# Interleaving the first half's forward and inverse transform blocks, splitting the first layer norm's batch 0 into two pieces, and reordering the tail of the inverse transform

A Trainium2 kernel in raw Bass, reviewed for correctness before it was run.

## The reference

~~~python
import numpy as np
import jax
import jax.numpy as jnp
def _softmax(x, axis=-1):
    return jax.nn.softmax(x, axis=axis)
def _gelu(x):
    return jax.nn.gelu(x, approximate=True)
def _silu(x):
    return jax.nn.silu(x)
def _sigmoid(x):
    return jax.nn.sigmoid(x)
def _layernorm(x, axis=-1, eps=1e-05):
    m = jnp.mean(x, axis=axis, keepdims=True)
    v = jnp.var(x, axis=axis, keepdims=True)
    return (x - m) / jnp.sqrt(v + eps)
def _scatter_add(tgt, idx, src, axis=0):
    return tgt.at[idx].add(src)
def _segment_sum(src, seg, n):
    return jax.ops.segment_sum(src, seg, n)
kernel_name = 'mk_seq_postln_d2_jaxref_r8_37ae21'
def setup_inputs(seed: int=0):
    np.random.seed(seed)
    _w = jnp.asarray
    def _L0_attn_setup():
        import jax, jax.numpy as jnp
        import numpy as np
        key = jax.random.key(seed)
        kx, kt = jax.random.split(key)
        b, n, d = (4, 512, 128)
        x = jax.random.normal(kx, (b, n, d), dtype=jnp.float32)
        t = jax.random.normal(kt, (n, d), dtype=jnp.float32)
        return {'x': x, 't': t}
    _L0_attn_in = _L0_attn_setup()
    def _L0_ffn_setup():
        import jax, jax.numpy as jnp
        import numpy as np
        B, T, C, H, E, K = (4, 128, 128, 128, 8, 2)
        def _swiglu(x):
            a, b = jnp.split(x, 2, axis=-1)
            return jax.nn.silu(a) * b
        key = jax.random.key(seed)
        ks = jax.random.split(key, 6)
        s = 0.02
        x = jax.random.normal(ks[0], (B, T, C), jnp.float32)
        w_shared_in = jax.random.normal(ks[1], (C, 2 * H), jnp.float32) * s
        w_shared_out = jax.random.normal(ks[2], (H, C), jnp.float32) * s
        w1_shared = jax.random.normal(ks[3], (C, 2 * H), jnp.float32) * s
        w2 = jax.random.normal(ks[4], (E, H, C), jnp.float32) * s
        w_gate = jax.random.normal(ks[5], (C, E), jnp.float32) * s
        gate_bias = jnp.zeros((E,), jnp.float32)
        return {'x': x, 'w_shared_in': w_shared_in, 'w_shared_out': w_shared_out, 'w1_shared': w1_shared, 'w2': w2, 'w_gate': w_gate, 'gate_bias': gate_bias}
    _L0_ffn_in = _L0_ffn_setup()
    def _L1_attn_setup():
        import jax, jax.numpy as jnp
        import numpy as np
        key = jax.random.key(seed)
        k1, k2, k3, k4, k5 = jax.random.split(key, 5)
        B, L, D = (4, 512, 128)
        return {'x': jax.random.normal(k1, (B, L, D), dtype=jnp.float32), 'phazor': jax.random.normal(k2, (D, 2), dtype=jnp.float32), 'phazor_init': jax.random.normal(k3, (D, 2), dtype=jnp.float32), 'last_conv_re': jax.random.normal(k4, (D,), dtype=jnp.float32), 'last_conv_im': jax.random.normal(k5, (D,), dtype=jnp.float32)}
    _L1_attn_in = _L1_attn_setup()
    def _L1_ffn_setup():
        import jax, jax.numpy as jnp
        import numpy as np
        B, T, C, H, E, K = (4, 128, 128, 128, 8, 2)
        def _swiglu(x):
            a, b = jnp.split(x, 2, axis=-1)
            return jax.nn.silu(a) * b
        key = jax.random.key(seed)
        ks = jax.random.split(key, 6)
        s = 0.02
        x = jax.random.normal(ks[0], (B, T, C), jnp.float32)
        w_shared_in = jax.random.normal(ks[1], (C, 2 * H), jnp.float32) * s
        w_shared_out = jax.random.normal(ks[2], (H, C), jnp.float32) * s
        w1_shared = jax.random.normal(ks[3], (C, 2 * H), jnp.float32) * s
        w2 = jax.random.normal(ks[4], (E, H, C), jnp.float32) * s
        w_gate = jax.random.normal(ks[5], (C, E), jnp.float32) * s
        gate_bias = jnp.zeros((E,), jnp.float32)
        return {'x': x, 'w_shared_in': w_shared_in, 'w_shared_out': w_shared_out, 'w1_shared': w1_shared, 'w2': w2, 'w_gate': w_gate, 'gate_bias': gate_bias}
    _L1_ffn_in = _L1_ffn_setup()
    _d = {'L0_attn_x': _L0_attn_in['x'], 'L0_attn_t': _L0_attn_in['t'], 'L0_ffn_w_shared_in': _L0_ffn_in['w_shared_in'], 'L0_ffn_w_shared_out': _L0_ffn_in['w_shared_out'], 'L0_ffn_w1_shared': _L0_ffn_in['w1_shared'], 'L0_ffn_w2': _L0_ffn_in['w2'], 'L0_ffn_w_gate': _L0_ffn_in['w_gate'], 'L0_ffn_gate_bias': _L0_ffn_in['gate_bias'], 'L1_attn_phazor': _L1_attn_in['phazor'], 'L1_attn_phazor_init': _L1_attn_in['phazor_init'], 'L1_attn_last_conv_re': _L1_attn_in['last_conv_re'], 'L1_attn_last_conv_im': _L1_attn_in['last_conv_im'], 'L1_ffn_w_shared_in': _L1_ffn_in['w_shared_in'], 'L1_ffn_w_shared_out': _L1_ffn_in['w_shared_out'], 'L1_ffn_w1_shared': _L1_ffn_in['w1_shared'], 'L1_ffn_w2': _L1_ffn_in['w2'], 'L1_ffn_w_gate': _L1_ffn_in['w_gate'], 'L1_ffn_gate_bias': _L1_ffn_in['gate_bias']}
    _x0 = _d['L0_attn_x']
    _d['L0_attn_x'] = jax.random.normal(jax.random.fold_in(jax.random.key(seed), 1), (4, 1024, 128), dtype=_x0.dtype)
    del _x0
    return _d
def reference(L0_attn_x, L0_attn_t, L0_ffn_w_shared_in, L0_ffn_w_shared_out, L0_ffn_w1_shared, L0_ffn_w2, L0_ffn_w_gate, L0_ffn_gate_bias, L1_attn_phazor, L1_attn_phazor_init, L1_attn_last_conv_re, L1_attn_last_conv_im, L1_ffn_w_shared_in, L1_ffn_w_shared_out, L1_ffn_w1_shared, L1_ffn_w2, L1_ffn_w_gate, L1_ffn_gate_bias):
    def _L0_attn_ref(x, t):
        import jax, jax.numpy as jnp
        import numpy as np
        b, n, d = x.shape
        L = 2 * n
        xf = jnp.fft.rfft(x.astype(jnp.float32), n=L, axis=1)
        tf = jnp.fft.rfft(t.astype(jnp.float32), n=L, axis=0)
        y = jnp.fft.irfft(xf * tf[None], n=L, axis=1)[:, :n, :]
        return y.astype(x.dtype)
    def _L0_ffn_ref(x, w_shared_in, w_shared_out, w1_shared, w2, w_gate, gate_bias):
        import jax, jax.numpy as jnp
        import numpy as np
        B, T, C, H, E, K = (4, 128, 128, 128, 8, 2)
        def _swiglu(x):
            a, b = jnp.split(x, 2, axis=-1)
            return jax.nn.silu(a) * b
        Bx, Tx, Cx = x.shape
        S = Bx * Tx
        fx = x.reshape(S, Cx)
        shared_out = _swiglu(fx @ w_shared_in) @ w_shared_out
        logits = fx @ w_gate + gate_bias
        probs = jax.nn.softmax(logits, axis=-1)
        top_val, top_idx = jax.lax.top_k(probs, K)
        wdense = jnp.zeros((S, E), probs.dtype).at[jnp.arange(S)[:, None], top_idx].add(top_val)
        hid = _swiglu(fx @ w1_shared)
        routed_out = jnp.zeros_like(shared_out)
        for e in range(E):
            routed_out = routed_out + wdense[:, e:e + 1] * (hid @ w2[e])
        return (shared_out + routed_out).reshape(Bx, Tx, Cx)
    def _L1_attn_ref(x, phazor, phazor_init, last_conv_re, last_conv_im):
        import jax, jax.numpy as jnp
        import numpy as np
        B, L, D = x.shape
        in_dtype = x.dtype
        x = x.astype(jnp.float32)
        ph = jax.lax.complex(phazor[:, 0], phazor[:, 1])
        ph_init = jax.lax.complex(phazor_init[:, 0], phazor_init[:, 1])
        last_conv = jax.lax.complex(last_conv_re, last_conv_im)
        mag = jnp.abs(ph)
        ph = ph / mag * jnp.exp(-mag)
        t = jnp.arange(L)[:, None]
        prog = ph[None, :] ** t
        filt = prog * ph_init[None, :]
        filt_fft = jnp.fft.fft(filt, n=2 * L, axis=0)
        x_fft = jnp.fft.fft(x, n=2 * L, axis=1)
        conv = jnp.fft.ifft(filt_fft[None, :, :] * x_fft, axis=1)[:, :L, :]
        conv_with_past = conv + last_conv[None, None, :] * prog[None, :, :] * ph[None, None, :]
        return conv_with_past.real.astype(in_dtype)
    def _L1_ffn_ref(x, w_shared_in, w_shared_out, w1_shared, w2, w_gate, gate_bias):
        import jax, jax.numpy as jnp
        import numpy as np
        B, T, C, H, E, K = (4, 128, 128, 128, 8, 2)
        def _swiglu(x):
            a, b = jnp.split(x, 2, axis=-1)
            return jax.nn.silu(a) * b
        Bx, Tx, Cx = x.shape
        S = Bx * Tx
        fx = x.reshape(S, Cx)
        shared_out = _swiglu(fx @ w_shared_in) @ w_shared_out
        logits = fx @ w_gate + gate_bias
        probs = jax.nn.softmax(logits, axis=-1)
        top_val, top_idx = jax.lax.top_k(probs, K)
        wdense = jnp.zeros((S, E), probs.dtype).at[jnp.arange(S)[:, None], top_idx].add(top_val)
        hid = _swiglu(fx @ w1_shared)
        routed_out = jnp.zeros_like(shared_out)
        for e in range(E):
            routed_out = routed_out + wdense[:, e:e + 1] * (hid @ w2[e])
        return (shared_out + routed_out).reshape(Bx, Tx, Cx)
    x = L0_attn_x
    x = _layernorm(x + _L0_attn_ref(x, L0_attn_t), axis=-1)
    x = _layernorm(x + _L0_ffn_ref(x, L0_ffn_w_shared_in, L0_ffn_w_shared_out, L0_ffn_w1_shared, L0_ffn_w2, L0_ffn_w_gate, L0_ffn_gate_bias), axis=-1)
    x = _layernorm(x + _L1_attn_ref(x, L1_attn_phazor, L1_attn_phazor_init, L1_attn_last_conv_re, L1_attn_last_conv_im), axis=-1)
    x = _layernorm(x + _L1_ffn_ref(x, L1_ffn_w_shared_in, L1_ffn_w_shared_out, L1_ffn_w1_shared, L1_ffn_w2, L1_ffn_w_gate, L1_ffn_gate_bias), axis=-1)
    return x
_drawn_inputs = setup_inputs
def setup_inputs(seed=0):
    import zlib
    import numpy as np
    out = dict(_drawn_inputs(seed))
    spreads = {'L0_ffn_gate_bias': (0.0, 0.8), 'L1_ffn_gate_bias': (0.0, 0.8)}
    factors = {'L0_ffn_w_shared_in': 8.0,
     'L0_ffn_w_shared_out': 8.0,
     'L0_ffn_w1_shared': 8.0,
     'L0_ffn_w2': 8.0,
     'L0_ffn_w_gate': 8.0,
     'L1_attn_last_conv_re': 7.005,
     'L1_attn_last_conv_im': 7.283,
     'L1_ffn_w_shared_in': 8.0,
     'L1_ffn_w_shared_out': 8.0,
     'L1_ffn_w1_shared': 8.0,
     'L1_ffn_w2': 8.0,
     'L1_ffn_w_gate': 8.0}
    for name, (base, spread) in spreads.items():
        noise = np.random.default_rng([zlib.crc32(name.encode()), seed]).standard_normal(out[name].shape)
        drawn = base * np.exp(spread * noise) if base else spread * noise
        out[name] = jnp.asarray(drawn.astype(out[name].dtype))
    for name, factor in factors.items():
        out[name] = (out[name] * factor).astype(out[name].dtype)
    return out
~~~

## The kernel before

This version passed the check below.

Parts that the change does not touch are left out, as marked.

~~~python
import numpy as np
import concourse.bass as bass
from concourse import mybir
from contextlib import ExitStack
F32 = mybir.dt.float32
ALU = mybir.AluOpType
ACT = mybir.ActivationFunctionType
AX = mybir.AxisListType
ADD, SUB, MUL = ALU.add, ALU.subtract, ALU.mult
P = 128
BATCH, TIME = 4, 1024
TAPS = 512
CHUNKS = TIME // P
WIDE = BATCH * P
HALF = WIDE // 2
GROUP = 512
TILES = GROUP // P
EXPERTS = 8
HALF_EXPERTS = EXPERTS // 2
EPS = 1e-5
FFT = 1536
BLOCKS = 6
ORDER = [3, 1, 5, 2, 4, 0]
ROOT = float(np.sqrt(3.0) / 2)
ROOT_P = float(1.0 / np.sqrt(P))
GROUPS = 2 * BATCH
UNITS = 2 * GROUPS
ROUTES = 2 * BATCH
NT = 2 * TILES
LAST = UNITS - 1
PARTS = 2
PART_TILES = TILES // PARTS
LOGITS = NT * EXPERTS
STRIP = 32
STRIPS = P // STRIP
STRIP_TOKENS = NT * P // STRIPS
DOUBLINGS = 10
SMALL_TABLES = 3
# ... lines 39 to 67 left out
def constants():
    return {
        "fwd": np.ascontiguousarray(forward_matrices().transpose(2, 0, 1, 3)),
        "inv": np.ascontiguousarray(inverse_matrices().transpose(2, 0, 1, 3)),
        "ident": np.eye(P, dtype=np.float32),
        "centre": (np.eye(P) - 1.0 / P).astype(np.float32),
        "rank": np.tile(np.arange(EXPERTS, 0, -1, dtype=np.float32), (P, 1, 1)),
    }
FWD = ["d06", "d24", "s15", "H", "re3", "V3", "d15", "A", "D", "B", "C", "re1", "re5", "V1", "V5",
       "E", "F", "G", "Em", "Ep", "Fm", "Fp", "V2", "V4", "re2", "re4", "k0", "k6"]
T_DVE = ["delta", "re3", "V3", "A", "C", "re1", "re5", "V1", "V5", "Em", "Ep", "Fm", "Fp", "re2", "re4",
         "k0", "k6"]
INV = ["a", "rm", "cc", "sm", "aR", "t2", "r", "g", "v", "uu", "p", "m", "gv", "s", "um",
       "e", "o", "ep", "t1", "q", "y3", "y0", "y6", "f", "qr", "qm", "w", "y1", "y5", "y7", "y2", "y4"]
U_READY = {1: "V1", 5: "V5", 3: "V3", 2: "re2", 4: "re4", 0: "k6"}
ROUTES_OF = [(0, 1), (2,), (3,), (4,), (5,), (6,), (7,)]
ROUTE_OF = {batch: r for r, batches in enumerate(ROUTES_OF) for batch in batches}
GATE_STEPS = 16
def gate_steps(r):
    return GATE_STEPS * r + (2 if r else 0)
PAIRS = [(0, 6), (2, 2), (1, 4), (3, 4)]
T_READY = {1: "V1", 5: "V5", 3: "V3", 2: "re2", 4: "re4", 0: "k6"}
def after(steps, name):
    return steps.index(name) + 1
TURNS = [(kind, 0, i) for kind in "fi" for i in range(BLOCKS)] + [(turn[0], 1, int(turn[1])) for turn in (
    "f0", "f1", "f2", "f3", "i0", "f4", "i1", "f5", "i2", "i3", "i4", "i5")]
ROUTE_SLOT = {1: 1, 3: 2, 5: 3, 7: 4, 9: 5, 11: 6}
TURN_SLOT = {3: (6, 7)}
NEXT_TURN = {2: (4, 5)}
def channel_turns():
    order = [(1, 0), (1, 1), (1, 2), (1, 3)]
    for n in range(UNITS):
        for k in NEXT_TURN.get(n, ()):
            order.append((1, k))
        if 0 <= n - 2 < GROUPS:
            order.append((2, n - 2))
        if 0 <= n - 4 < GROUPS:
            order.append((3, n - 4))
# ... lines 106 to 108 left out
CH_TURN = {key: i for i, key in enumerate(channel_turns())}
def build(nc, d, out):
    ctx = ExitStack()
    with ctx:
        def sb(name, shape, dt=F32):
            return ctx.enter_context(nc.sbuf_tensor(name, shape, dt))
        def sem(name):
            return ctx.enter_context(nc.semaphore(name))
        xy = sb("xy", [P, CHUNKS, WIDE])
        y_all = xy[:].rearrange("p n (b c) -> p n b c", b=BATCH)
        def home(n, first=0, count=TILES):
            at = n % 2 * TILES + first
            return y_all[:, at:at + count, n % GROUPS // 2, :]
# ... lines 122 to 180 left out
        ps = [ctx.enter_context(nc.psum_tensor(f"ps{i}", [P, GROUP], F32)) for i in range(8)]
# ... lines 182 to 193 left out
        gates = nc.dram_tensor("gates", (ROUTES, 2 * EXPERTS * TILES, P), F32).ap()
# ... lines 195 to 216 left out
        squared, pool_ve, pool_rs, normed = sem("squared"), sem("pool_ve"), sem("pool_rs"), sem("normed")
        driven, scanned, turned, subbed = sem("driven"), sem("scanned"), sem("turned"), sem("subbed")
        z_ready, z_added = sem("z_ready"), sem("z_added")
        squared3, pool_ve3, pool_rs3, normed3 = sem("squared3"), sem("pool_ve3"), sem("pool_rs3"), sem("normed3")
        stored = sem("stored")
        x_dram = d["L0_attn_x"].rearrange("b (n p) c -> p n b c", p=P)
        out_dram = out.rearrange("b (g n p) c -> p b g n c", p=P, g=2)
        T_KEPT = 2 * (BLOCKS - 1) + 1
        def spectra_after(half, i):
            return 2 * ((BLOCKS - 1) * half + i + 1)
        def x_turn(n):
            return CH_TURN[(1, n) if n < GROUPS else (3, n - GROUPS)] + 1
        LN1_STEPS = NT + 6
        SMALL_STEPS = 2 + 4 * (DOUBLINGS - 1) + 6 * SMALL_TABLES
        TABLES = DOUBLINGS - SMALL_TABLES
        block = ctx.enter_context(nc.Block())
        @block.sync
        def _(sp):
            sp.dma_start(t_in, d["L0_attn_t"].rearrange("(n p) c -> p n c", p=P)).then_inc(t_loaded, 16)
            for half in range(2):
                b = 2 * half
                for i, (n, step) in enumerate(PAIRS):
                    sp.dma_start(y_all[:, n:n + step + 1:step, b], x_dram[:, n:n + step + 1:step, b]).then_inc(
                        x_loaded[half][i], 16)
                if half == 0:
# ... lines 242 to 255 left out
            def write_gates(r):
                sp.wait_ge(gate_copied, r + 1)
                batches = ROUTES_OF[r]
                target = gates[batches[0]:batches[-1] + 1].rearrange("r a c -> (r a) c")
                sp.dma_start(target, gateT[r % 2][0:len(batches) * NT * EXPERTS]).then_inc(gate_written[r % 2], 16)
            def spread_part(n, r, g, part):
                first_row = (2 * g + part) * HALF_EXPERTS * TILES
# ... lines 263 to 293 left out
            for part in range(PARTS):
                sp.wait_ge(normed, LAST + part + 1)
                at = part * PART_TILES
                sp.dma_start(out_dram[:, BATCH - 1, 1, at:at + PART_TILES], home(LAST, at, PART_TILES)).then_inc(stored, 16)
            sp.wait_ge(stored, 16 * (GROUPS - 1 + PARTS))
        @block.tensor
        def _(pe):
# ... lines 301 to 444 left out
            def slot(n):
# ... lines 446 to 471 left out
                else:
                    experts(n, between)
            def half1_block(kind, i):
                transform_block(TURNS.index((kind, 1, i)))
            def keep_running(count):
                for _ in range(count):
                    mm(to_ch[:, 0:HALF], idle_rows[:, 0:P], idle_rows, start=True, stop=True)
# ... lines 479 to 486 left out
                transform_block(turn)
            filter_block(3)
            pe.wait_ge(fwd_loaded[2], 16)
            filter_block(4)
            filter_block(5)
            for turn in range(3, 6):
                transform_block(turn)
            pe.wait_ge(inv_loaded, 16)
            for turn in range(6, 13):
                transform_block(turn)
            pe.wait_ge(const_loaded, 16 * 3)
            pe.wait_ge(weights_loaded[0], 16 * (5 + STRIPS))
            for count in (16, 20, 24, 28, 32):
                pe.wait_ge(dve_inv[0], count)
                keep_running(3)
            for count in (NT, LN1_STEPS, LN1_STEPS + NT):
                pe.wait_ge(dve_ln1, count)
                keep_running(3)
            channels(1, 0)
            channels(1, 1)
            half1_block("f", 1)
            logits(0)
            channels(1, 2)
            half1_block("f", 2)
            turn_logits(0)
            channels(1, 3)
            half1_block("f", 3)
            logits(1)
            hidden_shared(0)
            turn_logits(1)
            half1_block("i", 0)
            half1_block("f", 4)
            hidden_routed(0)
            half1_block("i", 1)
            half1_block("f", 5)
            turn_gates(0)
            half1_block("i", 2)
            hidden_shared(1)
            half1_block("i", 3)
            half1_block("i", 4)
            hidden_routed(1)
# ... lines 528 to 532 left out
        def _(act):
            run = nc.scalar.activation
            act.dma_start(fwd[:, 1:4:2], d["fwd"][:, 1:4:2]).then_inc(fwd_loaded[0], 16)
            for b in (1, 3):
                for i, (n, step) in enumerate(PAIRS):
                    act.dma_start(y_all[:, n:n + step + 1:step, b], x_dram[:, n:n + step + 1:step, b]).then_inc(
                        x_loaded[b // 2][i], 16)
            act.dma_start(ident[:], d["ident"]).then_inc(const_loaded, 16)
            act.dma_start(centre[:], d["centre"]).then_inc(const_loaded, 16)
            act.dma_start(rank[:], d["rank"]).then_inc(const_loaded, 16)
            def keep_filter(i):
# ... lines 544 to 548 left out
                at = 3 * k + 1
                run(t_spec[:, at:at + 2], t_ps[i % 2][:, 0:2 * P].rearrange("p (a c) -> p a c", a=2), ACT.Copy).then_inc(t_kept, 1)
                run(t_spec[:, at + 2], t_ps[i % 2][:, 0:P], ACT.Copy).then_inc(t_kept, 1)
            def keep_inverse(half, i):
                turn = TURNS.index(("i", half, i))
                act.wait_ge(z_block, 6 * half + i + 1)
                for o in range(2):
                    run(u[half][ORDER[i]][o], turn_ps[turn][:, o * HALF:(o + 1) * HALF], ACT.Copy).then_inc(z_kept, 1)
            def centre_weights(l):
                act.wait_ge(weights_loaded[l], 16 * (5 + STRIPS))
                for e in range(1 + EXPERTS):
                    run(junk[e], w_out[l][:, e], ACT.Copy, scale=-1.0 / P, accum_out=w_mean[l][:, e:e + 1]).then_inc(mean_found, 1)
                for e in range(1 + EXPERTS):
                    act.wait_ge(mean_found, l * (1 + EXPERTS) + e + 1)
                    run(w_out[l][:, e], w_out[l][:, e], ACT.Identity, bias=w_mean[l][:, e:e + 1]).then_inc(centred, 1)
            def normalise1(k):
                b, g = k // 2, k % 2
                act.wait_ge(pool_ln1, (b + 1) * 2)
                for t in range(TILES):
                    chunk = g * TILES + t
                    last_ = run(y_all[:, chunk, b, :], y_all[:, chunk, b, :], ACT.Identity,
                                bias=sh1[:, b, chunk:chunk + 1], scale=rs1[:, b, chunk:chunk + 1])
                last_.then_inc(normed1, 1)
            def copy_channels(norm, k):
                turn = CH_TURN[(norm, k)]
                act.wait_ge(ch_ready, turn + 1)
                if norm == 2:
                    if k >= 4:
                        act.wait_ge(driven, 2 * (k - 3))
                    target = x2T[k % 4]
# ... lines 579 to 584 left out
                run(target, to_ch[:], ACT.Copy).then_inc(ch_copied, 1)
            def silu(n, kind):
                act.wait_ge(gate_done, 2 * n + kind + 1)
                if n:
                    act.wait_ge(h_done, 2 * n + kind - 1)
                run(sil[kind], gate_ps[:], ACT.Silu).then_inc(silu_done, 1)
            def keep_logits(r):
                act.wait_ge(logits_done, r + 1)
# ... lines 593 to 595 left out
            def exponentials(r):
                count = len(ROUTES_OF[r])
                act.wait_ge(dve_gate, gate_steps(r) + 2 * count)
                run(expo[:, 0:count * NT], shifted[:, 0:count * NT], ACT.Exp).then_inc(exp_done, 1)
            def copy_gates(r):
                act.wait_ge(gate_turned, r + 1)
# ... lines 602 to 655 left out
            def factor_products():
                act.wait_ge(tab_sums, 2 * TABLES)
                act.wait_ge(dve_inv[1], len(INV))
                run(in_re, cosT[:], ACT.Copy, scale=phazor_init[:, 0:1]).then_inc(act_tab, 1)
                run(factor[0], sinT[:], ACT.Copy, scale=phazor_init[:, 1:2]).then_inc(act_tab, 1)
# ... lines 661 to 690 left out
                    squares3(n - 3)
                for k in TURN_SLOT.get(n, ()):
                    copy_channels(1, k)
                if 0 <= n - 3 < GROUPS:
                    normalise3(n - 3)
            for i in range(BLOCKS):
                keep_filter(i)
            centre_weights(0)
            for i in range(BLOCKS):
                keep_inverse(0, i)
            centre_weights(1)
            normalise1(0)
            normalise1(1)
            copy_channels(1, 0)
            normalise1(2)
            copy_channels(1, 1)
            normalise1(3)
            copy_channels(1, 2)
            keep_logits(0)
            copy_channels(1, 3)
            keep_logits(1)
            keep_inverse(1, 0)
            exponentials(0)
            silu(0, 0)
            table_products(3)
            keep_inverse(1, 1)
# ... lines 717 to 736 left out
        def _(pool):
# ... lines 738 to 742 left out
            for l in range(2):
                nc.gpsimd.memset(w_gate[l][:], 0.0).then_inc(padded, 1)
                nc.gpsimd.memset(bias[l][:], 0.0).then_inc(padded, 1)
            nc.gpsimd.memset(half_neg[:], -0.5).then_inc(set_up, 1)
            nc.gpsimd.memset(eps[:], EPS).then_inc(set_up, 1)
            nc.gpsimd.memset(half_pos[:], 0.5).then_inc(set_up, 1)
            nc.gpsimd.memset(euler[:], float(np.e)).then_inc(set_up, 1)
# ... lines 750 to 752 left out
            def decay():
# ... lines 754 to 758 left out
                pool.wait_ge(pool_col, 2)
                tt(col[:, 3:4], col[:, 2:3], half_pos[:, 0:1], ALU.pow).then_inc(pool_col, 1)
                tt(col[:, 4:5], col[:, 2:3], half_neg[:, 0:1], ALU.pow).then_inc(pool_col, 1)
                pool.wait_ge(pool_col, 4)
                ts_(powers[:, 0, 0:2], phazor[:], col[:, 4:5], None, MUL).then_inc(pool_col, 1)
                ts_(col[:, 5:6], col[:, 3:4], -1.0, None, MUL).then_inc(pool_col, 1)
                pool.wait_ge(pool_col, 6)
                tt(col[:, 6:7], euler[:, 0:1], col[:, 5:6], ALU.pow).then_inc(pool_col, 1)
                pool.wait_ge(pool_col, 7)
            def square_power(j):
# ... lines 769 to 771 left out
                tt(powers[:, j, 3:4], im, im, MUL).then_inc(pool_tab, 1)
                ts_(powers[:, j + 1, 1:2], re, im, 2.0, MUL, MUL).then_inc(pool_tab, 1)
                pool.wait_ge(pool_tab, 2 + 4 * j + 3)
                tt(zr[:, j + 1:j + 2], powers[:, j, 2:3], powers[:, j, 3:4], SUB).then_inc(pool_tab, 1)
            def small_table(j):
                tmp = table_tmp(j)
                n, re, im = 1 << j, zr[:, j:j + 1], zi[:, j:j + 1]
                done = 2 + 4 * (DOUBLINGS - 1) + 6 * j
                pool.wait_ge(pool_tab, done)
                if j == 0:
                    pool.wait_ge(centred, 2 * (1 + EXPERTS))
                ts_(cosT[:, n:2 * n], cosT[:, 0:n], re, None, MUL).then_inc(pool_tab, 1)
                ts_(tmp[0], sinT[:, 0:n], im, None, MUL).then_inc(pool_tab, 1)
                ts_(sinT[:, n:2 * n], cosT[:, 0:n], im, None, MUL).then_inc(pool_tab, 1)
                ts_(tmp[1], sinT[:, 0:n], re, None, MUL).then_inc(pool_tab, 1)
                pool.wait_ge(pool_tab, done + 4)
                tt(cosT[:, n:2 * n], cosT[:, n:2 * n], tmp[0], SUB).then_inc(pool_tab, 1)
                tt(sinT[:, n:2 * n], sinT[:, n:2 * n], tmp[1], ADD).then_inc(pool_tab, 1)
# ... lines 790 to 801 left out
                tt(col[:, 9:10], last[:, 1:2], re, MUL).then_inc(pool_col, 1)
                tt(col[:, 12:13], last[:, 0:1], re, MUL).then_inc(pool_col, 1)
                tt(col[:, 13:14], last[:, 0:1], im, MUL).then_inc(pool_col, 1)
                pool.wait_ge(pool_col, 11)
                tt(col[:, 10:11], col[:, 12:13], col[:, 8:9], SUB).then_inc(pool_col, 1)
                tt(col[:, 11:12], col[:, 13:14], col[:, 9:10], ADD).then_inc(pool_col, 1)
            def product_sums(half, i):
                k, turn = ORDER[i], 6 * half + i
                pool.wait_ge(products, 2 * (turn + 1))
                p0, p1 = prod[turn % 2]
                tt(spec[half][k][0], p0[:, 0:HALF], p0[:, HALF:2 * HALF], SUB).then_inc(spectra, 1)
                tt(spec[half][k][1], p1[:, 0:HALF], p1[:, HALF:2 * HALF], ADD).then_inc(spectra, 1)
            def scale_shift1(b):
                pool.wait_ge(dve_ln1, (b + 1) * LN1_STEPS)
                tt(rs1[:, b], ve1[:, b], half_neg[:], ALU.pow).then_inc(pool_ln1, 1)
                pool.wait_ge(pool_ln1, b * 2 + 1)
                tt(sh1[:, b], nm1[:, b], rs1[:, b], MUL).then_inc(pool_ln1, 1)
            def root(n):
                pool.wait_ge(squared, n + 1)
                tt(ve[n % 2][:], ssq[n % 2][:], eps[:, 0:TILES], ADD).then_inc(pool_ve, 1)
                pool.wait_ge(pool_ve, n + 1)
                if n >= 2:
                    pool.wait_ge(normed, n - 1)
                tt(rs[n % 2][:], ve[n % 2][:], half_neg[:, 0:TILES], ALU.pow).then_inc(pool_rs, 1)
            def last_root(part):
                at = slice(part * TILES // PARTS, (part + 1) * TILES // PARTS)
                pool.wait_ge(squared, LAST + part + 1)
                tt(ve[LAST % 2][:, at], ssq[LAST % 2][:, at], eps[:, at], ADD).then_inc(pool_ve, 1)
                pool.wait_ge(pool_ve, LAST + part + 1)
                if part == 0:
                    pool.wait_ge(normed, LAST - 1)
                tt(rs[LAST % 2][:, at], ve[LAST % 2][:, at], half_neg[:, at], ALU.pow).then_inc(pool_rs, 1)
            def root3(m):
                pool.wait_ge(squared3, m + 1)
                tt(ve3[m % 2][:], ssq3[m % 2][:], eps[:, 0:TILES], ADD).then_inc(pool_ve3, 1)
                pool.wait_ge(pool_ve3, m + 1)
                if m >= 2:
                    pool.wait_ge(normed3, m - 1)
                tt(rs3[m % 2][:], ve3[m % 2][:], half_neg[:, 0:TILES], ALU.pow).then_inc(pool_rs3, 1)
            def drive_state(m):
                lo, hi = m % 2 * GROUP, (m % 2 + 1) * GROUP
# ... lines 843 to 851 left out
                pool.wait_ge(scanned, 2 * m + 2)
                tt(drive[0][m % 2], state[0][:, lo:hi], cosT[:, lo:hi], MUL).then_inc(turned, 1)
                tt(drive[1][m % 2], state[1][:, lo:hi], sinT[:, lo:hi], MUL).then_inc(turned, 1)
                pool.wait_ge(turned, 2 * m + 2)
                if m >= 2:
                    pool.wait_ge(z_ready, m - 1)
                tt(zT[m % 2], drive[0][m % 2], drive[1][m % 2], SUB).then_inc(subbed, 1)
            def slot(n):
                if n:
                    root(n - 1)
                for k in (*NEXT_TURN.get(n + 1, ()), *TURN_SLOT.get(n + 1, ())):
                    if k % 2 == 0:
                        scale_shift1(k // 2)
                if 0 <= n - 2 < GROUPS:
                    drive_state(n - 2)
                if 0 <= n - 3 < GROUPS:
                    root3(n - 3)
                if 0 <= n - 2 < GROUPS:
                    turn_state(n - 2)
                if n == 1:
                    factor_sums()
            decay()
            for j in range(4):
                square_power(j)
            for i in range(BLOCKS - 1):
                product_sums(0, i)
            for j in range(4, DOUBLINGS - 1):
                square_power(j)
            scale_shift1(0)
            scale_shift1(1)
            product_sums(1, 0)
            small_table(0)
            small_table(1)
            product_sums(1, 1)
            small_table(2)
            product_sums(1, 2)
            product_sums(1, 3)
            table_sums(3)
            product_sums(1, 4)
            for j in range(4, DOUBLINGS):
                table_sums(j)
            first_state()
# ... lines 894 to 898 left out
        def _(dve):
            tt, ts_, stt = nc.vector.tensor_tensor, nc.vector.tensor_scalar, nc.vector.scalar_tensor_tensor
            def filter_sums(piece):
                t = [t_in[:, n, :] for n in range(4)]
                A, C, Em, Ep = (t_w[:, i, :] for i in range(4))
                U = [[t_u[:, k, i, :] for i in range(2)] for k in range(BLOCKS)]
                if piece == 0:
                    dve.wait_ge(t_loaded, 16)
                    ts_(t[0][0:1, :], t[0][0:1, :], 1.0, None, ADD).then_inc(dve_t, 1)
                    dve.wait_ge(dve_t, after(T_DVE, "delta"))
                    tt(U[3][0], t[0], t[2], SUB).then_inc(dve_t, 1)
                    tt(U[3][1], t[1], t[3], SUB).then_inc(dve_t, 1)
                if piece == 1:
                    stt(A, t[2], 0.5, t[0], MUL, ADD).then_inc(dve_t, 1)
                    stt(C, t[1], 0.5, t[3], MUL, ADD).then_inc(dve_t, 1)
                    dve.wait_ge(dve_t, after(T_DVE, "A"))
                    stt(U[1][0], t[1], ROOT, A, MUL, ADD).then_inc(dve_t, 1)
                    stt(U[5][0], t[1], -ROOT, A, MUL, ADD).then_inc(dve_t, 1)
                    dve.wait_ge(dve_t, after(T_DVE, "C"))
                    stt(U[1][1], t[2], ROOT, C, MUL, ADD).then_inc(dve_t, 1)
                    stt(U[5][1], t[2], -ROOT, C, MUL, ADD).then_inc(dve_t, 1)
                if piece == 2:
                    tt(Em, t[0], t[3], SUB).then_inc(dve_t, 1)
                    tt(Ep, t[0], t[3], ADD).then_inc(dve_t, 1)
                    tt(U[4][1], t[1], t[2], SUB).then_inc(dve_t, 1)
                    tt(U[2][1], t[1], t[2], ADD).then_inc(dve_t, 1)
                    dve.wait_ge(dve_t, after(T_DVE, "Fp"))
                    stt(U[2][0], U[4][1], 0.5, Em, MUL, ADD).then_inc(dve_t, 1)
                    stt(U[4][0], U[2][1], -0.5, Ep, MUL, ADD).then_inc(dve_t, 1)
                    tt(U[0][0], Ep, U[2][1], ADD).then_inc(dve_t, 1)
                    tt(U[0][1], Em, U[4][1], SUB).then_inc(dve_t, 1)
            def forward_transform(half, piece):
                step = fwd_step[half]
                D, E, Em, Ep, Fm, Fp, d06, d24, s15, d15, A, B, F, G, H, C = work[half]
# ... lines 933 to 936 left out
                def own(name):
                    dve.wait_ge(step, after(FWD, name))
                if piece == 0:
                    have(0)
# ... lines 941 to 973 left out
                if piece == 3:
# ... lines 975 to 977 left out
                    own("Fp")
                    stt(v[2][0], Fm, 0.5, Em, MUL, ADD).then_inc(step, 1)
                    stt(v[4][0], Fp, -0.5, Ep, MUL, ADD).then_inc(step, 1)
                    tt(v[0][0], Ep, Fp, ADD).then_inc(step, 1)
                    tt(v[0][1], Em, Fm, SUB).then_inc(step, 1)
            def multiply_spectra(half, i):
                k, turn = ORDER[i], 6 * half + i
                bank = turn_ps[TURNS.index(("f", half, i))]
                if half == 0:
                    dve.wait_ge(t_kept, 2 * (i + 1) if k else T_KEPT)
                dve.wait_ge(x_block, turn + 1)
                if turn == BLOCKS + 1:
                    dve.wait_ge(z_block, BLOCKS)
                elif turn >= 2:
                    dve.wait_ge(spectra, spectra_after((turn - 2) // BLOCKS, (turn - 2) % BLOCKS))
                x = bank[:].rearrange("p (o b c) -> p o b c", o=2, b=2)
                for which in range(2):
# ... lines 995 to 997 left out
            def inverse_transform(half, part):
# ... lines 999 to 1004 left out
                def own(name):
                    dve.wait_ge(step, after(INV, name))
                if part == 0:
                    dve.wait_ge(z_kept, kept + 6)
# ... lines 1009 to 1012 left out
                    own("cc")
                    tt(aR, a, R3, ADD).then_inc(step, 1)
                    tt(t2, cc, S3, SUB).then_inc(step, 1)
                    stt(r, cc, 0.5, S3, MUL, ADD).then_inc(step, 1)
                    stt(g_, a, 0.5, R3, MUL, SUB).then_inc(step, 1)
                if part == 1:
                    dve.wait_ge(z_kept, kept + 10)
# ... lines 1020 to 1024 left out
                    tt(gv, g_, v, ADD).then_inc(step, 1)
                    stt(s_, rm, ROOT, uu, MUL, ADD).then_inc(step, 1)
                    stt(um, rm, -ROOT, uu, MUL, ADD).then_inc(step, 1)
                if part == 2:
                    dve.wait_ge(z_kept, kept + 12)
                    own("um")
                    tt(e, R0, R6, ADD).then_inc(step, 1)
                    tt(o, R0, R6, SUB).then_inc(step, 1)
                    own("e")
                    tt(ep, e, p, ADD).then_inc(step, 1)
                    own("o")
                    tt(t1, o, m, SUB).then_inc(step, 1)
                    stt(q, m, 0.5, o, MUL, ADD).then_inc(step, 1)
                    own("t1")
                    tt(y[3], t1, t2, ADD).then_inc(step, 1)
                    tt(y[0], ep, aR, ADD).then_inc(step, 1)
                    tt(y[6], ep, aR, SUB).then_inc(step, 1)
                    stt(f, p, -0.5, e, MUL, ADD).then_inc(step, 1)
                if part == 3:
                    own("y3")
                    tt(qr, q, r, ADD).then_inc(step, 1)
                    tt(qm, q, r, SUB).then_inc(step, 1)
                    own("f")
                    stt(w, sm, ROOT, f, MUL, ADD).then_inc(step, 1)
                    own("qm")
                    tt(y[1], qr, s_, ADD).then_inc(step, 1)
                    tt(y[5], qr, s_, SUB).then_inc(step, 1)
                    tt(y[7], qm, um, ADD).then_inc(step, 1)
                    own("w")
                    tt(y[2], w, gv, ADD).then_inc(step, 1)
                    tt(y[4], w, gv, SUB).then_inc(step, 1)
            def moments1(b):
                stats, sums = stats1[:, b * NT:(b + 1) * NT], sums1[:, b * NT:(b + 1) * NT]
                dve.wait_ge(dve_inv[b // 2], len(INV))
                for n in range(NT):
                    nc.vector.bn_stats(stats[:, n, :], y_all[:, n, b, :]).then_inc(dve_ln1, 1)
                even, odd = stats[:, :, 1:3], stats[:, :, 4:6]
                done = b * LN1_STEPS + NT
                dve.wait_ge(dve_ln1, done)
                tt(sums, even, odd, ADD).then_inc(dve_ln1, 1)
                tt(dm1[:, b], even[:, :, 0], odd[:, :, 0], SUB).then_inc(dve_ln1, 1)
                dve.wait_ge(dve_ln1, done + 1)
                ts_(nm1[:, b], sums[:, :, 0], -0.5, None, MUL).then_inc(dve_ln1, 1)
                dve.wait_ge(dve_ln1, done + 2)
                stt(qm1[:, b], dm1[:, b], 0.25, dm1[:, b], MUL, MUL).then_inc(dve_ln1, 1)
                ts_(se1[:, b], sums[:, :, 1], 1.0 / P, EPS, MUL, ADD).then_inc(dve_ln1, 1)
                dve.wait_ge(dve_ln1, done + 5)
                tt(ve1[:, b], se1[:, b], qm1[:, b], ADD).then_inc(dve_ln1, 1)
            def best(target, source):
                nc.vector.tensor_reduce(target, source, AX.X, ALU.max).then_inc(dve_gate, 1)
            def route_first(r):
                batches = ROUTES_OF[r]
                done, count = gate_steps(r), len(batches) * NT
                def own(n):
                    dve.wait_ge(dve_gate, done + n)
                def all_(tile):
                    return tile[:, 0:count]
                def over_experts(ap):
                    return ap.unsqueeze(2).to_broadcast([P, count, EXPERTS])
                def strips(ap):
# ... lines 1085 to 1090 left out
                for i, b in enumerate(batches):
                    at = slice(i * NT, (i + 1) * NT)
                    tt(shifted[:, at].rearrange("p (j h) e -> p j h e", h=2), r_logit(b),
                       strips(peak[:, at]).unsqueeze(3).to_broadcast([P, STRIPS, 2, EXPERTS]), SUB).then_inc(dve_gate, 1)
                first_ = 2 * len(batches)
                own(first_)
                stt(key_, all_(shifted), 0.0, rank[:].to_broadcast([P, count, EXPERTS]), ALU.is_equal, MUL).then_inc(dve_gate, 1)
                own(first_ + 1)
                best(all_(top), key_)
                own(first_ + 2)
                tt(key_, key_, over_experts(all_(top)), ALU.is_equal).then_inc(dve_gate, 1)
            def route_second(r):
                batches = ROUTES_OF[r]
                done, count = gate_steps(r) + 2 * (len(batches) - 1), len(batches) * NT
                def own(n):
                    dve.wait_ge(dve_gate, done + n)
                def all_(tile):
                    return tile[:, 0:count]
# ... lines 1109 to 1112 left out
                dve.wait_ge(exp_done, r + 1)
                nc.vector.tensor_reduce(all_(total), all_(expo), AX.X, ADD).then_inc(dve_gate, 1)
                own(6)
                nc.vector.reciprocal(all_(rtotal), all_(total)).then_inc(dve_gate, 1)
                own(5)
                stt(rest, key_, -2.0, all_(expo), MUL, ADD).then_inc(dve_gate, 1)
                own(8)
                best(all_(peak2), rest)
# ... lines 1121 to 1136 left out
                tt(gate[:, 0:groups].rearrange("p g e t -> p g t e"), key_.rearrange("p (g t) e -> p g t e", t=TILES),
                   over_experts(all_(rtotal)).rearrange("p (g t) e -> p g t e", t=TILES), MUL).then_inc(dve_gate, 1)
            def hidden(n, kind):
                dve.wait_ge(up_done, 2 * n + kind + 1)
                dve.wait_ge(silu_done, 2 * n + kind + 1)
                if kind == 0:
                    target, up = h_shared[n % 2], shared_ps
                else:
                    target, up = (routed_ps if n else h_first)[:], routed_ps
                tt(target, up[:], sil[kind], MUL).then_inc(h_done, 1)
            def scale_rows(n, between):
                dve.wait_ge(h_done, 2 * n + 2)
                rows = routed_ps if n else h_first
                if n == 1:
                    dve.wait_ge(spectra, spectra_after(1, BLOCKS - 2))
                for e in range(EXPERTS):
                    if e % HALF_EXPERTS == 0:
# ... lines 1154 to 1177 left out
                        dve.wait_ge(scanned, 2 * m - 1 + part)
                    start = state[part][:, lo - 1:lo] if m % 2 else col[:, 10 + part:11 + part]
                    nc.vector.tensor_tensor_scan(state[part][:, lo:hi], col[:, 6:7].to_broadcast([P, GROUP]),
                                                 drive[part][m % 2], start, MUL, ADD).then_inc(scanned, 1)
            def slot(n):
                if n:
                    add_input(n - 1)
                if n == 1:
                    inverse_transform(1, 2)
                if 2 <= n + 1 < UNITS:
                    hidden(n + 1, 0)
                if n + 1 in TURN_SLOT:
                    moments1(TURN_SLOT[n + 1][0] // 2)
                if n - 1 in ROUTE_SLOT:
                    route_first(ROUTE_SLOT[n - 1])
                if 2 <= n + 1 < UNITS:
                    hidden(n + 1, 1)
                if n - 1 in ROUTE_SLOT:
                    route_second(ROUTE_SLOT[n - 1])
                if n == 1:
                    inverse_transform(1, 3)
                if n + 1 in NEXT_TURN:
                    moments1(NEXT_TURN[n + 1][0] // 2)
                between = {}
                if 0 <= n - 3 < GROUPS:
                    between[2 if n - 1 in ROUTE_SLOT else 7] = lambda: add_tokens(n - 3)
                if 2 <= n + 1 < UNITS:
                    scale_rows(n + 1, between)
                if 0 <= n - 2 < GROUPS:
                    scan(n - 2)
            nc.vector.memset(idle_rows, 0.0).then_inc(rows_set, 1)
            filter_sums(0)
            filter_sums(1)
            forward_transform(0, 0)
            forward_transform(0, 1)
            filter_sums(2)
            forward_transform(0, 2)
            multiply_spectra(0, 0)
            forward_transform(0, 3)
            for i in range(1, 6):
                multiply_spectra(0, i)
            forward_transform(1, 0)
            for part in range(4):
                inverse_transform(0, part)
            moments1(0)
            moments1(1)
            multiply_spectra(1, 0)
            forward_transform(1, 1)
            forward_transform(1, 2)
            multiply_spectra(1, 1)
            forward_transform(1, 3)
            multiply_spectra(1, 2)
            multiply_spectra(1, 3)
            route_first(0)
            multiply_spectra(1, 4)
            route_second(0)
            hidden(0, 0)
            hidden(0, 1)
            multiply_spectra(1, 5)
# ... lines 1237 to 1246 left out
INPUTS = ["L0_attn_x", "L0_attn_t", "L0_ffn_w_shared_in", "L0_ffn_w_shared_out", "L0_ffn_w1_shared", "L0_ffn_w2",
# ... lines 1248 to 1250 left out
def kernel(**inputs):
# ... lines 1252 to 1255 left out
    for name, value in [(n, inputs[n]) for n in INPUTS] + list(constants().items()):
        a = np.ascontiguousarray(value)
        arrays[f"in_{name}"] = a
        aps[name] = nc.dram_tensor(f"in_{name}", a.shape, mybir.dt.from_np(a.dtype), kind="ExternalInput").ap()
    out = nc.dram_tensor("out_0", (BATCH, TIME, P), F32, kind="ExternalOutput").ap()
# ... lines 1261 to 1264 left out
~~~

## The change

The change shortens the path from the first convolution to the first feed-forward group. Half 0 now alternates forward and inverse blocks as half 1 already does. The inverse transform finishes chunks 0 to 3 first, and layer norm 1 of batch 0 runs in two four-chunk pieces, so normalising, transposing and the first shared hidden product can start while chunks 4 to 7 are still being finished. Semaphore counts for the norm come from a table of pieces instead of one fixed step count.

~~~diff
--- before.py
+++ after.py
@@ -77,21 +77,27 @@
        "E", "F", "G", "Em", "Ep", "Fm", "Fp", "V2", "V4", "re2", "re4", "k0", "k6"]
 T_DVE = ["delta", "re3", "V3", "A", "C", "re1", "re5", "V1", "V5", "Em", "Ep", "Fm", "Fp", "re2", "re4",
          "k0", "k6"]
 INV = ["a", "rm", "cc", "sm", "aR", "t2", "r", "g", "v", "uu", "p", "m", "gv", "s", "um",
-       "e", "o", "ep", "t1", "q", "y3", "y0", "y6", "f", "qr", "qm", "w", "y1", "y5", "y7", "y2", "y4"]
+       "e", "o", "ep", "t1", "q", "y3", "y0", "f", "qr", "w", "y1", "y2", "y6", "qm", "y5", "y7", "y4"]
 U_READY = {1: "V1", 5: "V5", 3: "V3", 2: "re2", 4: "re4", 0: "k6"}
 ROUTES_OF = [(0, 1), (2,), (3,), (4,), (5,), (6,), (7,)]
 ROUTE_OF = {batch: r for r, batches in enumerate(ROUTES_OF) for batch in batches}
 GATE_STEPS = 16
+LN1_PIECES = [(0, 0, TILES), (0, TILES, TILES), (1, 0, NT), (2, 0, NT), (3, 0, NT)]
+def ln1_steps(piece):
+    return sum(count + 6 for _, _, count in LN1_PIECES[:piece])
+def ln1_piece(k):
+    return k if k < 2 else k // 2 + 1
 def gate_steps(r):
     return GATE_STEPS * r + (2 if r else 0)
 PAIRS = [(0, 6), (2, 2), (1, 4), (3, 4)]
 T_READY = {1: "V1", 5: "V5", 3: "V3", 2: "re2", 4: "re4", 0: "k6"}
 def after(steps, name):
     return steps.index(name) + 1
-TURNS = [(kind, 0, i) for kind in "fi" for i in range(BLOCKS)] + [(turn[0], 1, int(turn[1])) for turn in (
-    "f0", "f1", "f2", "f3", "i0", "f4", "i1", "f5", "i2", "i3", "i4", "i5")]
+TURNS = [(turn[0], half, int(turn[1])) for half, turns in enumerate((
+    ("f0", "f1", "f2", "i0", "f3", "i1", "f4", "i2", "f5", "i3", "i4", "i5"),
+    ("f0", "f1", "f2", "f3", "i0", "f4", "i1", "f5", "i2", "i3", "i4", "i5"))) for turn in turns]
 ROUTE_SLOT = {1: 1, 3: 2, 5: 3, 7: 4, 9: 5, 11: 6}
 TURN_SLOT = {3: (6, 7)}
 NEXT_TURN = {2: (4, 5)}
 def channel_turns():
@@ -225,9 +231,8 @@
         def spectra_after(half, i):
             return 2 * ((BLOCKS - 1) * half + i + 1)
         def x_turn(n):
             return CH_TURN[(1, n) if n < GROUPS else (3, n - GROUPS)] + 1
-        LN1_STEPS = NT + 6
         SMALL_STEPS = 2 + 4 * (DOUBLINGS - 1) + 6 * SMALL_TABLES
         TABLES = DOUBLINGS - SMALL_TABLES
         block = ctx.enter_context(nc.Block())
         @block.sync
@@ -495,15 +500,16 @@
             for turn in range(6, 13):
                 transform_block(turn)
             pe.wait_ge(const_loaded, 16 * 3)
             pe.wait_ge(weights_loaded[0], 16 * (5 + STRIPS))
-            for count in (16, 20, 24, 28, 32):
+            for count in (16, 20, 24, after(INV, "y2")):
                 pe.wait_ge(dve_inv[0], count)
                 keep_running(3)
-            for count in (NT, LN1_STEPS, LN1_STEPS + NT):
+            for count in (TILES, ln1_steps(1)):
                 pe.wait_ge(dve_ln1, count)
                 keep_running(3)
             channels(1, 0)
+            hidden_shared(0)
             channels(1, 1)
             half1_block("f", 1)
             logits(0)
             channels(1, 2)
@@ -511,9 +517,8 @@
             turn_logits(0)
             channels(1, 3)
             half1_block("f", 3)
             logits(1)
-            hidden_shared(0)
             turn_logits(1)
             half1_block("i", 0)
             half1_block("f", 4)
             hidden_routed(0)
@@ -562,9 +567,9 @@
                     act.wait_ge(mean_found, l * (1 + EXPERTS) + e + 1)
                     run(w_out[l][:, e], w_out[l][:, e], ACT.Identity, bias=w_mean[l][:, e:e + 1]).then_inc(centred, 1)
             def normalise1(k):
                 b, g = k // 2, k % 2
-                act.wait_ge(pool_ln1, (b + 1) * 2)
+                act.wait_ge(pool_ln1, (ln1_piece(k) + 1) * 2)
                 for t in range(TILES):
                     chunk = g * TILES + t
                     last_ = run(y_all[:, chunk, b, :], y_all[:, chunk, b, :], ACT.Identity,
                                 bias=sh1[:, b, chunk:chunk + 1], scale=rs1[:, b, chunk:chunk + 1])
@@ -699,10 +704,10 @@
             for i in range(BLOCKS):
                 keep_inverse(0, i)
             centre_weights(1)
             normalise1(0)
+            copy_channels(1, 0)
             normalise1(1)
-            copy_channels(1, 0)
             normalise1(2)
             copy_channels(1, 1)
             normalise1(3)
             copy_channels(1, 2)
@@ -810,13 +815,15 @@
                 pool.wait_ge(products, 2 * (turn + 1))
                 p0, p1 = prod[turn % 2]
                 tt(spec[half][k][0], p0[:, 0:HALF], p0[:, HALF:2 * HALF], SUB).then_inc(spectra, 1)
                 tt(spec[half][k][1], p1[:, 0:HALF], p1[:, HALF:2 * HALF], ADD).then_inc(spectra, 1)
-            def scale_shift1(b):
-                pool.wait_ge(dve_ln1, (b + 1) * LN1_STEPS)
-                tt(rs1[:, b], ve1[:, b], half_neg[:], ALU.pow).then_inc(pool_ln1, 1)
-                pool.wait_ge(pool_ln1, b * 2 + 1)
-                tt(sh1[:, b], nm1[:, b], rs1[:, b], MUL).then_inc(pool_ln1, 1)
+            def scale_shift1(piece):
+                b, first_, count = LN1_PIECES[piece]
+                at = slice(first_, first_ + count)
+                pool.wait_ge(dve_ln1, ln1_steps(piece + 1))
+                tt(rs1[:, b, at], ve1[:, b, at], half_neg[:, 0:count], ALU.pow).then_inc(pool_ln1, 1)
+                pool.wait_ge(pool_ln1, piece * 2 + 1)
+                tt(sh1[:, b, at], nm1[:, b, at], rs1[:, b, at], MUL).then_inc(pool_ln1, 1)
             def root(n):
                 pool.wait_ge(squared, n + 1)
                 tt(ve[n % 2][:], ssq[n % 2][:], eps[:, 0:TILES], ADD).then_inc(pool_ve, 1)
                 pool.wait_ge(pool_ve, n + 1)
@@ -860,9 +867,9 @@
                 if n:
                     root(n - 1)
                 for k in (*NEXT_TURN.get(n + 1, ()), *TURN_SLOT.get(n + 1, ())):
                     if k % 2 == 0:
-                        scale_shift1(k // 2)
+                        scale_shift1(ln1_piece(k))
                 if 0 <= n - 2 < GROUPS:
                     drive_state(n - 2)
                 if 0 <= n - 3 < GROUPS:
                     root3(n - 3)
@@ -876,10 +883,10 @@
             for i in range(BLOCKS - 1):
                 product_sums(0, i)
             for j in range(4, DOUBLINGS - 1):
                 square_power(j)
-            scale_shift1(0)
-            scale_shift1(1)
+            for piece in range(3):
+                scale_shift1(piece)
             product_sums(1, 0)
             small_table(0)
             small_table(1)
             product_sums(1, 1)
@@ -1037,40 +1044,45 @@
                     stt(q, m, 0.5, o, MUL, ADD).then_inc(step, 1)
                     own("t1")
                     tt(y[3], t1, t2, ADD).then_inc(step, 1)
                     tt(y[0], ep, aR, ADD).then_inc(step, 1)
-                    tt(y[6], ep, aR, SUB).then_inc(step, 1)
                     stt(f, p, -0.5, e, MUL, ADD).then_inc(step, 1)
                 if part == 3:
                     own("y3")
                     tt(qr, q, r, ADD).then_inc(step, 1)
-                    tt(qm, q, r, SUB).then_inc(step, 1)
                     own("f")
                     stt(w, sm, ROOT, f, MUL, ADD).then_inc(step, 1)
-                    own("qm")
+                    own("qr")
                     tt(y[1], qr, s_, ADD).then_inc(step, 1)
-                    tt(y[5], qr, s_, SUB).then_inc(step, 1)
-                    tt(y[7], qm, um, ADD).then_inc(step, 1)
                     own("w")
                     tt(y[2], w, gv, ADD).then_inc(step, 1)
+                if part == 4:
+                    tt(y[6], ep, aR, SUB).then_inc(step, 1)
+                    tt(qm, q, r, SUB).then_inc(step, 1)
+                    tt(y[5], qr, s_, SUB).then_inc(step, 1)
+                    own("qm")
+                    tt(y[7], qm, um, ADD).then_inc(step, 1)
                     tt(y[4], w, gv, SUB).then_inc(step, 1)
-            def moments1(b):
-                stats, sums = stats1[:, b * NT:(b + 1) * NT], sums1[:, b * NT:(b + 1) * NT]
-                dve.wait_ge(dve_inv[b // 2], len(INV))
-                for n in range(NT):
-                    nc.vector.bn_stats(stats[:, n, :], y_all[:, n, b, :]).then_inc(dve_ln1, 1)
+            def moments1(piece):
+                b, first_, count = LN1_PIECES[piece]
+                at, here = slice(first_, first_ + count), slice(b * NT + first_, b * NT + first_ + count)
+                stats, sums = stats1[:, here], sums1[:, here]
+                done = ln1_steps(piece)
+                dve.wait_ge(dve_inv[b // 2], after(INV, "y2") if first_ + count == TILES else len(INV))
+                for n in range(count):
+                    nc.vector.bn_stats(stats[:, n, :], y_all[:, first_ + n, b, :]).then_inc(dve_ln1, 1)
                 even, odd = stats[:, :, 1:3], stats[:, :, 4:6]
-                done = b * LN1_STEPS + NT
+                done += count
                 dve.wait_ge(dve_ln1, done)
                 tt(sums, even, odd, ADD).then_inc(dve_ln1, 1)
-                tt(dm1[:, b], even[:, :, 0], odd[:, :, 0], SUB).then_inc(dve_ln1, 1)
+                tt(dm1[:, b, at], even[:, :, 0], odd[:, :, 0], SUB).then_inc(dve_ln1, 1)
                 dve.wait_ge(dve_ln1, done + 1)
-                ts_(nm1[:, b], sums[:, :, 0], -0.5, None, MUL).then_inc(dve_ln1, 1)
+                ts_(nm1[:, b, at], sums[:, :, 0], -0.5, None, MUL).then_inc(dve_ln1, 1)
                 dve.wait_ge(dve_ln1, done + 2)
-                stt(qm1[:, b], dm1[:, b], 0.25, dm1[:, b], MUL, MUL).then_inc(dve_ln1, 1)
-                ts_(se1[:, b], sums[:, :, 1], 1.0 / P, EPS, MUL, ADD).then_inc(dve_ln1, 1)
+                stt(qm1[:, b, at], dm1[:, b, at], 0.25, dm1[:, b, at], MUL, MUL).then_inc(dve_ln1, 1)
+                ts_(se1[:, b, at], sums[:, :, 1], 1.0 / P, EPS, MUL, ADD).then_inc(dve_ln1, 1)
                 dve.wait_ge(dve_ln1, done + 5)
-                tt(ve1[:, b], se1[:, b], qm1[:, b], ADD).then_inc(dve_ln1, 1)
+                tt(ve1[:, b, at], se1[:, b, at], qm1[:, b, at], ADD).then_inc(dve_ln1, 1)
             def best(target, source):
                 nc.vector.tensor_reduce(target, source, AX.X, ALU.max).then_inc(dve_gate, 1)
             def route_first(r):
                 batches = ROUTES_OF[r]
@@ -1186,19 +1198,20 @@
                     inverse_transform(1, 2)
                 if 2 <= n + 1 < UNITS:
                     hidden(n + 1, 0)
                 if n + 1 in TURN_SLOT:
-                    moments1(TURN_SLOT[n + 1][0] // 2)
+                    moments1(ln1_piece(TURN_SLOT[n + 1][0]))
                 if n - 1 in ROUTE_SLOT:
                     route_first(ROUTE_SLOT[n - 1])
                 if 2 <= n + 1 < UNITS:
                     hidden(n + 1, 1)
                 if n - 1 in ROUTE_SLOT:
                     route_second(ROUTE_SLOT[n - 1])
                 if n == 1:
                     inverse_transform(1, 3)
+                    inverse_transform(1, 4)
                 if n + 1 in NEXT_TURN:
-                    moments1(NEXT_TURN[n + 1][0] // 2)
+                    moments1(ln1_piece(NEXT_TURN[n + 1][0]))
                 between = {}
                 if 0 <= n - 3 < GROUPS:
                     between[2 if n - 1 in ROUTE_SLOT else 7] = lambda: add_tokens(n - 3)
                 if 2 <= n + 1 < UNITS:
@@ -1219,9 +1232,11 @@
             forward_transform(1, 0)
             for part in range(4):
                 inverse_transform(0, part)
             moments1(0)
+            inverse_transform(0, 4)
             moments1(1)
+            moments1(2)
             multiply_spectra(1, 0)
             forward_transform(1, 1)
             forward_transform(1, 2)
             multiply_spectra(1, 1)
~~~

## The check

The check is the build for the chip, then a run in the instruction-level simulator with its race detector on. The run must end, and the outputs must be finite and agree with the reference within bounds. The ways it can end:

A. it passes
B. a data race: two accesses to the same memory (SBUF, PSUM or DRAM) that nothing orders, a PSUM bank conflict among them
C. a semaphore race: a wait that different increments can meet, or an increment or clear that is not ordered with a wait and can change what the wait sees
D. deadlock or hang: instructions wait on each other for ever, whether the build finds the cycle, the simulator stops, or the run times out
E. NaN or inf turns up in an output or on the way
F. wrong values: finite, but they differ from the reference by more than the check allows
G. a read of memory that was never written or still holds another tile's data, or an access out of bounds
H. the build refuses the kernel: no space, an operand or instruction that the hardware rules do not allow, or a check of the builder such as low-precision accumulation
I. the chip stops the program with an error

## The review, before the run

**Inverse tail.** The new `INV` still has 32 names. The issue order e, o, ep, t1, q, y3, y0, f / qr, w, y1, y2 / y6, qm, y5, y7, y4 matches the list.
- `own("qr")` covers y1 and y5, `own("w")` covers y2 and y4, and `own("qm")` covers y7.
- y6 and qm read ep, aR, q and r, all covered by `own("t1")` and `own("y3")`.
- `after(INV, "y2")` is 27, at which point y0 to y3 are written.
- Part 4 is called for both halves.
- Scratch aliasing (w or qr over q, r, ep or aR) is defined in omitted lines. It is a small risk, since qm and y6 now read later.

**Layer norm counts.** `ln1_steps` gives 0, 10, 20, 34, 48, 62. Each piece makes `count` plus 6 increments, and its internal waits done+1, +2 and +5 fit.
- Pool adds 2 to `pool_ln1` per piece. `normalise1` waits for 2, 4, 6, 6, 8, 8, 10, 10.
- DVE runs pieces 0, 1, 2, then 3 at slot 1 and 4 at slot 2. Pool follows the same order.
- Piece 0 touches chunks 0–3 while part 4 writes chunks 4–7, so normalising in place is disjoint.
- Pool's small tables still follow `scale_shift1(2)`, which implies that all 32 inverse steps are done.

**ACT and PE order.** `copy_channels(1, 0)` after `normalise1(0)` needs only PE's `channels(1, 0)`, whose PE predecessors wait for at most `ln1_steps(1)`. No cycle is visible. `hidden_shared(0)` moves ahead of half 1's f1 to f3. This is safe only if `gate_ps` and the shared bank are not among those turns' banks, which the omitted lines decide.

**Half 0 turns.** `x_block` and `z_block` still count f0..f5 and i0..i5 in order. `multiply_spectra` finds its bank through `TURNS.index`. Its `z_block` wait of 6 still means i5, which is still turn 11. i0 needs the products of f0 and filter block 0, both earlier on PE, so waiting for them does not deadlock.

**Least trusted place: the loaded matrices on PE.** The main PE sequence around the transforms is unchanged:

`for turn in range(3, 6): transform_block(turn)`
`pe.wait_ge(inv_loaded, 16)`
`for turn in range(6, 13): transform_block(turn)`

With the old `TURNS`, turns 3 to 5 were f3, f4 and f5, and turn 6 was i0. The wait therefore stood just before the first inverse block. With the new list turn 3 is i0, turn 4 is f3 and turn 5 is i1.

Two inverse blocks now read the `inv` matrices before PE has waited for the DMA that writes them. The other waits on i0's path lead to `t_loaded`, `x_loaded`, `fwd_loaded`, `param_loaded`, `rows_set`, `set_up`, `pool_col`, `pool_tab`, `dve_t`, `fwd_step`, `t_block`, `t_kept`, `x_block`, `products` and `spectra`. None of these is raised by the `inv` load.

The wait on `fwd_loaded[2]` does not stand in for it. The Trainium skill's page on DMA says that only the full completion count shows a transfer's data has landed, and that sharing a queue does not order completions.

A wait inside the omitted body of `transform_block` would close this, but the explicit wait between the two loops suggests there is none. The DMA write of `inv` and the TensorE reads in turns 3 and 5 are therefore unordered, whatever the timing. If the load were also late, the matmul would read unwritten NaN, but the race exists either way.

**Numerics.** The same arithmetic runs on the same slices. Nothing there moves the result.

Chances: A 9%, B 75%, C 2%, D 4%, E 2%, F 3%, G 4%, H 1%, I 0%.

Forecast: B

## The result

The version failed with a data race.

~~~text
RaceCondition: Single-core race (core 0)
READ(third) without proper synchronization with prior op WRITE(third) that updates inv_loaded to 16, but this READ only waited on inv_loaded >= 0. The prior op is SDMA packets on HWDGE queue of SP (qSPDynamicHW) engines 0,1,2,3,4,5,6,7,8,9,10,11,12,13,14,15 (#11 on engine 0).
Prior Instruction I-63 :  SP DMACopy out=[dt.float32@third_set+3072:[[8704, 128], [1, 3072]]] in=[dt.float32@in_inv_set:[[3072, 128], [1, 3072]]] queue=qSPDynamicHW mode=Copy oob_is_err=True cce_op=AluOpType.bypass single_packet=False ant_dge_precooked=True  update:S[inv_loaded]+=16
Current Instruction I-250 :  PE Matmult wait:S[spectra]>=2 out=[dt.float32@ps0_set:[[512, 128], [1, 256]]] in=[dt.float32@first_set+8704:[[10240, 128], [1, 256]], dt.float32@third_set+4608:[[8704, 128], [1, 128]]] start_tensor_calc=True stop_tensor_calc=False tile_size=(128, 128) tile_position=(0, 0) 
~~~

## The repair

A later version passed the same check. Against the failing version:

~~~diff
--- before.py
+++ after.py
@@ -88,21 +88,20 @@
     return sum(count + 6 for _, _, count in LN1_PIECES[:piece])
 def ln1_piece(k):
     return k if k < 2 else k // 2 + 1
 def gate_steps(r):
     return GATE_STEPS * r + (2 if r else 0)
 PAIRS = [(0, 6), (2, 2), (1, 4), (3, 4)]
 T_READY = {1: "V1", 5: "V5", 3: "V3", 2: "re2", 4: "re4", 0: "k6"}
 def after(steps, name):
     return steps.index(name) + 1
-TURNS = [(turn[0], half, int(turn[1])) for half, turns in enumerate((
-    ("f0", "f1", "f2", "i0", "f3", "i1", "f4", "i2", "f5", "i3", "i4", "i5"),
-    ("f0", "f1", "f2", "f3", "i0", "f4", "i1", "f5", "i2", "i3", "i4", "i5"))) for turn in turns]
+TURNS = [(kind, 0, i) for kind in "fi" for i in range(BLOCKS)] + [(turn[0], 1, int(turn[1])) for turn in (
+    "f0", "f1", "f2", "f3", "i0", "f4", "i1", "f5", "i2", "i3", "i4", "i5")]
 ROUTE_SLOT = {1: 1, 3: 2, 5: 3, 7: 4, 9: 5, 11: 6}
 TURN_SLOT = {3: (6, 7)}
 NEXT_TURN = {2: (4, 5)}
 def channel_turns():
     order = [(1, 0), (1, 1), (1, 2), (1, 3)]
     for n in range(UNITS):
         for k in NEXT_TURN.get(n, ()):
             order.append((1, k))
         if 0 <= n - 2 < GROUPS:
~~~

## Why

The fault is the new `TURNS` table meeting a wait that was placed by turn number.

PE runs `transform_block(turn)` over ranges of turn numbers, and the table decides what each number means. The relevant lines did not change:

`for turn in range(3, 6):`
`pe.wait_ge(inv_loaded, 16)`
`for turn in range(6, 13):`

Under the old table, half 0 had f0 to f5 at turns 0 to 5 and i0 to i5 at turns 6 to 11. The wait on `inv_loaded` therefore stood just before the first inverse block.

The new table for half 0 reads f0, f1, f2, i0, f3, i1, f4, i2, f5, i3, i4, i5. Counted from zero, turn 3 is i0, turn 4 is f3 and turn 5 is i1. The loop `range(3, 6)` now runs two inverse blocks before PE has waited for the matrices they multiply by.

The tool's message fits i0 of half 0. The failing matmul carries `wait:S[spectra]>=2`. `spectra_after(0, 0)` is 2 * (0 + 0 + 1) = 2, which is the count that `product_sums(0, 0)` brings about.

The operand offset agrees as well. The DMA writes 3072 values from `third_set+3072`, and the matmul reads from `third_set+4608`, which is 1536 further on. If the 3072 values are six blocks of 512, that offset is block 3, and `ORDER[0]` is 3. The block layout is inferred, because the lines that build the matrices are left out.

The `spectra` wait cannot replace the missing one. It follows the forward products, and no increment of `inv_loaded` lies on that chain. The tool says the same with `this READ only waited on inv_loaded >= 0`: nothing PE had waited on by then implied the load. The matmul also has `start_tensor_calc=True`, so it opens an accumulation group.

The repair puts the old `TURNS` expression back and changes nothing else. Turns 3 to 5 are f3 to f5 again and turn 6 is i0, so every inverse read stands behind `pe.wait_ge(inv_loaded, 16)` in PE's program order. This is a cure: the read is ordered after the full completion count of the load. Its price is the interleaving of half 0.

The rest of the change stays in the version that passed: the reordered `INV`, part 4 of the inverse transform, `LN1_PIECES`, the earlier `hidden_shared(0)` and the moved `copy_channels(1, 0)`. None of these has to do with the race.

A repair that keeps the interleaving would move the `inv_loaded` wait above `for turn in range(3, 6):`. It has not been run. It would make PE wait for the load sooner, and the evidence does not settle whether the interleaved order is otherwise sound. The report names one read only. The reuse of `turn_ps` banks in that order rests on left-out lines, and the passing version no longer uses the order. That i1 at turn 5 also stands before the wait follows from the same lines; a report on it is not shown.

## On a chip

It can do harm on a chip: if the load has not landed when PE reaches i0, the matmul multiplies by whatever that part of `third` holds and the outputs can be wrong; nothing printed here shows an error that the chip would raise for it. The Trainium skill's page on DMA says that the full completion count is what shows the data has landed, and nothing on i0's path waits for it. Whether the load would be late on a chip depends on timing and is not shown.

## The review in hindsight

The review was right, in letter and in cause. The deciding step was to renumber the turns and lay them against the unchanged loops: "With the new list turn 3 is i0, turn 4 is f3 and turn 5 is i1." It then listed the other waits on i0's path, found that none is raised by the `inv` load, and did not let the shared queue or `fwd_loaded[2]` stand in for the missing wait. The report confirms this with a matmul that waits for `spectra` at 2 and for `inv_loaded` at 0.

It rightly kept a reserve for the omitted body of `transform_block`, which might have held a wait of its own; the run shows that none covered this read.

One side remark went further than the lines allow. "If the load were also late, the matmul would read unwritten NaN" supposes that nothing else had been written to that part of `third`, which the printed code does not show. The forecast did not rest on it.

## What to carry to other kernels

When a table that gives meaning to index numbers is reordered, go through every loop and wait that uses those numbers and work out what each one now stands for. A load wait placed between two index ranges covers what its engine runs after it; a consumer that the new table moves into the first range loses that cover. For each consumer that moves earlier, list the waits before it on its own engine and check that one of them reaches, directly or through what another engine had waited for, the full completion count of each load it reads. A wait on another operand's semaphore need not order this one.
